# A change to a kernel

A Trainium2 kernel in raw Bass. Each change is traced through the code before it is run; then its result is given, and at the end why.

## The inputs

From the reference program:

~~~python
kernel_name = 'mk_decoder_preln_d1_seqx_r4_e0f460'
~~~

The reference program's inputs, by name, type and shape:

~~~text
x: float32 [16, 256, 512]
ctx_2048: float32 [16, 256, 512]
L0_attn_q_w: float32 [512, 512]
L0_attn_q_b: float32 [512]
L0_attn_k_w: float32 [512, 512]
L0_attn_k_b: float32 [512]
L0_attn_v_w: float32 [512, 512]
L0_attn_v_b: float32 [512]
L0_attn_o_w: float32 [512, 512]
L0_attn_o_b: float32 [512]
L0_xattn_ssm_kernel: float32 [32, 512]
L0_xattn_D: float32 [32]
L0_ffn_w_gate_up: float32 [2816, 512]
L0_ffn_w_down: float32 [512, 1408]
~~~

## The kernel

This version passes the check below. Parts that the changes do not touch are left out, as marked.

~~~python
from contextlib import ExitStack
import concourse.bass as bass
from concourse import mybir
F32 = mybir.dt.float32
F32R = mybir.dt.float32r
F16 = mybir.dt.float16
BF16 = mybir.dt.bfloat16
ALU = mybir.AluOpType
ACT = mybir.ActivationFunctionType
AX_X = mybir.AxisListType.X
P = 128
B, S, D = 16, 256, 512
TT, DT = S // P, D // P
H, HD = 16, 32
# ... lines 15 to 21 left out
LT = D // P
# ... lines 23 to 27 left out
TAPS = D + P
I_FF = 1408
CH = [(0, 512), (512, 512), (1024, 384)]
IT = I_FF // P
QMAX, EPS_Q = 127.0, 1e-8
FAR = 3.0e38
UP = 64.0
MAGIC = 1.5 * 2.0 ** 23
def reached(eng, sem, value):
    if not isinstance(value, int) or value > 0:
        eng.wait_ge(sem, value)
def shifted(tile, n, d0, nd):
# ... lines 40 to 43 left out
    return bass.AP(ap.tensor, ap.offset + d0 * HB, dims)
def alone(eng, sem):
    eng.wait_ge(sem, 1)
# ... lines 47 to 50 left out
JOBS0 = ([("X", m, 0, 0, 0) for m in range(TT)] + [("QK", m, 0, 0, 0) for m in range(DT)]
         + [("V", m, 0, 0, 0) for m in range(TT)] + [("X", m, 1, 0, 0) for m in range(TT)]
         + [("V", m, 1, 0, 0) for m in range(TT)])
# ... lines 54 to 56 left out
def round_jobs(i):
    return [j for j in ROUND if not isinstance(i, int) or 0 <= i + j[2] < B and (i, j[0]) != (0, "V")]
def count_before(i, size):
    if isinstance(i, int):
# ... lines 61 to 66 left out
def first_bank(i):
    return jobs_before(i if isinstance(i, int) else LOOP0) % G
def x_before(i):
    n_o = 2 if not isinstance(i, int) or i > 1 else 0
    return jobs_before(i) - n_o
def decoder(nc, x, ctxr, kerpad, dvec, wqT, wkT, wvT, woT, bq, bk, bv, bo, w1, w2, eye, anti, mask, out):
    x1d = nc.dram_tensor("x_after_attention", (B, S, D), F32, kind="Internal").ap()
    kvd = nc.dram_tensor("kv_pairs", (NQ, P, 2 * PM * PAIRS * HB), F16, kind="Internal").ap()
    tapd = nc.dram_tensor("taps", (NH, 2, TAPS), F16, kind="Internal").ap()
    with ExitStack() as top:
        eye_f = top.enter_context(nc.sbuf_tensor("eye_f", [P, P], F32))
        eye_b = top.enter_context(nc.sbuf_tensor("eye_b", [P, P], BF16))
        w_raw = [top.enter_context(nc.sbuf_tensor(f"w_raw{p}", [P, DT, D], F32)) for p in range(2)]
        with ExitStack() as ctx:
            attention(nc, ctx, x, wqT, wkT, wvT, woT, bq, bk, bv, bo, w1, eye, mask, x1d, eye_f, eye_b, w_raw,
                      ctxr, kerpad, dvec, kvd, tapd)
        with ExitStack() as ctx:
            mixer(nc, ctx, x1d, kvd, tapd, w1, w2, out, eye_f, eye_b, w_raw)
def attention(nc, ctx, x, wqT, wkT, wvT, woT, bq, bk, bv, bo, w1, eye, mask, x1d, eye_f, eye_b, w_raw,
              ctxr, kerpad, dvec, kvd, tapd):
    sb = lambda n, s, d: ctx.enter_context(nc.sbuf_tensor(n, s, d))
    ps = lambda n, s, d: ctx.enter_context(nc.psum_tensor(n, s, d))
    sem = lambda n: ctx.enter_context(nc.semaphore(n))
    w_hi = [sb(f"w{n}_hi", [P, DT, D], F16) for n in "qkvo"]
    w_lo = [sb(f"w{n}_lo", [P, DT, D], F16) for n in "qkvo"]
    mask_f = sb("mask_f", [P, S], F32)
    masked = [sb(f"masked{p}", [P, PCOL], F32) for p in range(2)]
    bq_s, bk_s = sb("bq_s", [P, DT], F32), sb("bk_s", [P, DT], F32)
    bv_b, bo_b = sb("bv_b", [P, D], F32), sb("bo_b", [P, D], F32)
    half_neg = sb("half_neg", [P, TT], F32)
# ... lines 97 to 104 stand in the diff
    mv = sb("mv", [P, TT, 2], F32)
    var_e = sb("var_e", [P, TT], F32)
    rstd = sb("rstd", [P, TT], F32)
    xT_hi = [sb(f"xT_hi{p}", [P, DT, S], F16) for p in range(2)]
    xT_lo = [sb(f"xT_lo{p}", [P, DT, S], F16) for p in range(2)]
    q_hi, q_lo = sb("q_hi", [P, DT, S], F16), sb("q_lo", [P, DT, S], F16)
    k_hi, k_lo = sb("k_hi", [P, DT, S], F16), sb("k_lo", [P, DT, S], F16)
    q_st = [sb(f"q_st{p}", [3 * HD, HPT, DT, S], F16) for p in range(2)]
    k_st = [sb(f"k_st{p}", [3 * HD, HPT, DT, S], F16) for p in range(2)]
    v_hi = [sb(f"v_hi{p}", [P, TT, H, VP], F16) for p in range(2)]
    v_lo = [sb(f"v_lo{p}", [P, TT, H, VP], F16) for p in range(2)]
    negmax = sb("negmax", [P, 2, TT], F32)
# ... lines 117 to 119 left out
    rsum = sb("rsum", [P, 2, TT, HPT], F32)
    att = [sb(f"att{p}", [P, TT, D], F32) for p in range(2)]
    aT_hi = sb("aT_hi", [P, TT, DT, P], F16)
    aT_lo = sb("aT_lo", [P, TT, DT, P], F16)
# ... lines 124 to 142 left out
    x_loaded = sem("x_loaded")
# ... lines 144 to 147 left out
    rstd_done = sem("rstd_done")
    raw_stats = sem("raw_stats")
    xn_done = sem("xn_done")
# ... lines 151 to 171 left out
        sem(n) for n in ("taps_in", "taps_made", "taps_high", "taps_low", "taps_stored"))
    has = lambda jobs, name: any(j[0] == name for j in jobs)
    his = lambda jobs, k: sum(j[0] != "O" for j in jobs[:k])
    SMALLS = [(bq_raw[:], bq), (bk_s[:], bk), (mask_f[:, S - P:], mask), (bv_b[:], bv.broadcast_to([P, D])), (bo_b[:], bo.broadcast_to([P, D]))]
    SMALL = len(SMALLS)
    def stack_parts(p):
        for j in range(HPT):
            rows = slice(HD * j, HD * j + HD)
            for r, (q, k) in enumerate(((q_hi, k_hi), (q_hi, k_lo), (q_lo, k_hi))):
                yield q_st[p][HD * r:HD * r + HD, j], q[rows]
                yield k_st[p][HD * r:HD * r + HD, j], k[rows]
    with nc.Block() as block:
        @block.sync
        def _(sp):
# ... lines 186 to 192 stand in the diff
            def stack(i, p, before):
                alone(sp, started)
                sp.wait_ge(g_free, before)
                for dst, src in stack_parts(p):
                    sp.dma_start(dst, src).then_inc(stacked, 16)
            def residual(i):
                sp.dma_start(x_res[:], x[bass.ds(i, 1)].rearrange("a (t p) d -> p (a t) d", p=P)).then_inc(res_loaded, 16)
            def store(i, done):
                alone(sp, started)
                sp.wait_ge(g_free, done)
                sp.dma_start(x1d[bass.ds(i, 1)].rearrange("a (t p) d -> p (a t) d", p=P), x_out[:]).then_inc(x_stored, 16)
            def load_ctx(i, k):
                alone(sp, started)
                reached(sp, kv_made, i * 4 + k - 1)
                sp.dma_start(c_in[k % 2][:], ctxr[bass.ds(i * 2 + k // 2, 1), :, PM * (k % 2):PM * (k % 2) + PM, :]
                             .rearrange("h p m c -> p (h m) c")).then_inc(ctx_in[k % 2], 16)
            def store_pairs(i, k):
                alone(sp, started)
                sp.wait_ge(kv_low, i * 4 + k + 1)
                sp.dma_start(kvd[bass.ds(i * 4 + k, 1)].rearrange("q p c -> p (q c)"),
# ... lines 213 to 220 left out
            sp.dma_start(tap_f[:, 0:D], kerpad[:, 0, :]).then_inc(taps_in, 16)
            sp.dma_start(tap_f[:, D:D + P - 1], kerpad[:, P - 1, D - P + 1:D]).then_inc(taps_in, 16)
# ... lines 223 to 226 left out
            def body(i, p):
                jobs = round_jobs(i)
                first, last = isinstance(i, int) and i == 0, isinstance(i, int) and i == B - 1
# ... lines 230 to 253 left out
            for g in range(2):
                sp.dma_start(w_raw[g][:], w1[g * DT * P:(g + 1) * DT * P].rearrange("(t p) d -> p t d", p=P)).then_inc(ahead_in, 16)
# ... lines 256 to 269 left out
        def _(pool):
# ... lines 271 to 274 left out
            def norm(i):
                pool.wait_ge(stats_done, i + 1)
                nc.gpsimd.tensor_tensor(var_e[:], mv[:, :, 1], eps[:], ALU.add).then_inc(var_done, 1)
                pool.wait_ge(var_done, i + 1)
                nc.gpsimd.tensor_tensor(rstd[:], var_e[:], half_neg[:], ALU.pow).then_inc(rstd_done, 1)
            def value_bias(i, p, g):
                pool.wait_ge(att_done, i * HPT + g + 1)
                a = att[p][:, :, g * P:(g + 1) * P]
                nc.gpsimd.tensor_tensor(a, a, bv_b[:, None, g * P:(g + 1) * P].broadcast_to([P, TT, P]),
                                        ALU.add).then_inc(attb_done, 1)
            def pairs(i, k):
# ... lines 286 to 288 left out
                nc.gpsimd.tensor_tensor(f[:, :, 0:4 * w].rearrange("p m (d c) -> p m d c", d=4),
                                        c[:, :, None, 0:w].broadcast_to([P, PM, 4, w]), shifted(c, PM, 0, 4), ALU.mult)
                nc.gpsimd.tensor_tensor(f[:, :, 4 * w:], c[:, :, 0:w // 2], c[:, :, w // 2:w], ALU.mult).then_inc(kv_made, 1)
# ... lines 292 to 301 left out
            def body(i, p):
                jobs = round_jobs(i)
                first = isinstance(i, int) and i == 0
                if has(jobs, "O"):
                    value_bias(i - 1, 1 - p, HPT - 1)
                    pool.wait_ge(res_loaded, i * 16)
                    nc.gpsimd.tensor_tensor(x_res[:], x_res[:], bo_b[:, None, :].broadcast_to([P, TT, D]),
# ... lines 309 to 333 left out
            nc.gpsimd.tensor_tensor(x_res[:], x_res[:], bo_b[:, None, :].broadcast_to([P, TT, D]),
                                    ALU.add).then_inc(res_biased, 1)
        @block.tensor
        def _(pe):
# ... lines 338 to 347 left out
            def job(i, p, n, k, jobs, step, bank, x_done):
# ... lines 349 to 351 left out
                if name == "X":
                    pe.wait_ge(xn_done, (i + off) * TT + m + 1)
                    for t in range(DT):
                        mm = nc.tensor.transpose(bank[:, t * P:(t + 1) * P], x_n[:, m, t * P:(t + 1) * P], eye_f[:])
# ... lines 356 to 386 left out
            def scores(hn, h, p):
                reached(pe, max_done, hn - 1)
# ... lines 389 to 393 left out
            def turn(hn, h):
                pe.wait_ge(exp_done, hn + 1)
                reached(pe, plo_done, hn - 1)
# ... lines 397 to 399 left out
            def values(hn, h, gn, p):
                pe.wait_ge(plo_done, hn + 1)
# ... lines 402 to 414 left out
            for k, j in enumerate(JOBS0):
# ... lines 416 to 419 left out
                job(0, 0, k, k, JOBS0, 0, g_ps[k % G], TT)
            pe.wait_ge(w_split, 4)
            pe.wait_ge(small_done, 1)
            def body(i, p):
                jobs, n0, bank0 = round_jobs(i), jobs_before(i), first_bank(i)
                first = isinstance(i, int) and i == 0
                pe.wait_ge(stacked, (i + 1) * (24 * 16))
                for s in range(H):
                    hn = i * H + s
                    scores(hn, s, p)
                    if s >= 2 or not first:
                        turn(hn - 2, (s - 2) % H)
# ... lines 432 to 438 left out
                    if s >= 3 or not first:
                        values(hn - 3, (s - 3) % H, i * HPT + (s - 3) // HPT, p if s >= 3 else 1 - p)
# ... lines 441 to 447 left out
            for s in (H, H + 1, H + 2):
                hn = (B - 1) * H + s
                if s < H + 2:
                    turn(hn - 2, s - 2)
                values(hn - 3, s - 3, (B - 1) * HPT + (s - 3) // HPT, 1)
# ... lines 453 to 456 left out
        def _(act):
            def high(i, p, n, job, bank):
# ... lines 459 to 463 left out
                if name == "X":
                    ins = nc.scalar.copy(xT_hi[q][:, :, m * P:(m + 1) * P], bank[:].rearrange("p (t c) -> p t c", t=DT))
                if name == "A":
                    ins = nc.scalar.copy(aT_hi[:, m], bank[:].rearrange("p (t c) -> p t c", t=DT))
                if name == "QK":
                    if m == 0:
                        reached(act, stacked, (i + off) * (24 * 16))
                    nc.scalar.activation(q_hi[:, m, :], bank[:, 0:S], ACT.Identity, bias=bq_s[:, m:m + 1])
                    ins = nc.scalar.activation(k_hi[:, m, :], bank[:, S:2 * S], ACT.Identity, bias=bk_s[:, m:m + 1])
                if name == "V":
                    ins = nc.scalar.copy(v_hi[q][:, m, :, 0:HD], bank[:].rearrange("p (h c) -> p h c", h=H))
                ins.then_inc(g_hi, 1)
            def exps(hn, h):
                act.wait_ge(max_done, hn + 1)
                reached(act, t_full, hn - 1)
                for t, (at, w) in enumerate(((0, P), (P, S))):
                    ins = nc.scalar.activation(prob[h % 2][:, at:at + w], masked[h % 2][:, at:at + w], ACT.Exp,
                                               bias=negmax[:, h % 2, t:t + 1], scale=-1.0)
                ins.then_inc(exp_done, 1)
            def prob_high(hn, h):
                act.wait_ge(t_full, hn + 1)
                reached(act, pv_done, hn - 1)
# ... lines 486 to 490 left out
            def weights_high(n):
# ... lines 492 to 494 left out
                else:
                    nc.scalar.activation(w_hi[n][:], raw[n], ACT.Copy, scale=UP).then_inc(w_hi_done, 1)
# ... lines 497 to 505 left out
            for k, j in enumerate(JOBS0):
                if k == TT:
# ... lines 508 to 512 left out
            def body(i, p):
                jobs, n0, bank0 = round_jobs(i), jobs_before(i), first_bank(i)
                for s in range(H + 1):
                    hn = i * H + s
# ... lines 517 to 519 left out
                    if s < H:
                        if s >= 2 or not (isinstance(i, int) and i == 0):
                            prob_high(hn - 2, (s - 2) % H)
                        exps(hn, s)
                    if s == PAIRS_HIGH[3] and not (isinstance(i, int) and i == 0):
# ... lines 525 to 535 left out
            for s in (H, H + 1):
                prob_high((B - 1) * H + s - 2, s - 2)
# ... lines 538 to 542 left out
        def _(dve):
            def low(i, p, n, job, bank, h):
                name, m, off, _, _ = job
                q = (p + off) % 2
                if name == "O":
# ... lines 548 to 550 left out
                    nc.vector.scalar_tensor_tensor(out=x_out[:, m, :], in0=bank[:], scalar=1.0 / UP, in1=x_res[:, m, :],
                                                   op0=ALU.mult, op1=ALU.add).then_inc(g_free, 1)
                    return
                dve.wait_ge(g_hi, h + 1)
                if name == "X":
                    ins = nc.vector.tensor_tensor(xT_lo[q][:, :, m * P:(m + 1) * P], bank[:].rearrange("p (t c) -> p t c", t=DT),
                                                  xT_hi[q][:, :, m * P:(m + 1) * P], ALU.subtract)
                if name == "A":
                    ins = nc.vector.tensor_tensor(aT_lo[:, m], bank[:].rearrange("p (t c) -> p t c", t=DT),
                                                  aT_hi[:, m], ALU.subtract)
                if name == "QK":
                    nc.vector.scalar_tensor_tensor(out=q_lo[:, m, :], in0=bank[:, 0:S], scalar=bq_s[:, m:m + 1],
                                                   in1=q_hi[:, m, :], op0=ALU.add, op1=ALU.subtract)
                    ins = nc.vector.scalar_tensor_tensor(out=k_lo[:, m, :], in0=bank[:, S:2 * S], scalar=bk_s[:, m:m + 1],
                                                         in1=k_hi[:, m, :], op0=ALU.add, op1=ALU.subtract)
                if name == "V":
                    ins = nc.vector.tensor_tensor(v_lo[q][:, m, :, 0:HD], bank[:].rearrange("p (h c) -> p h c", h=H),
                                                  v_hi[q][:, m, :, 0:HD], ALU.subtract)
                ins.then_inc(g_free, 1)
            def row_stats(i):
                dve.wait_ge(x_loaded, 16 * (i + 1))
                for t in range(TT):
                    ins = nc.vector.bn_stats(stats[:, t, :], x_in[:, t, :])
                ins.then_inc(raw_stats, 1)
                alone(dve, raw_stats)
                dve.wait_ge(raw_stats, i + 1)
                for t in range(TT):
                    ins = nc.vector.bn_aggr(mv[:, t, :], stats[:, t, :])
                ins.then_inc(stats_done, 1)
            def normalise(i, after):
# ... lines 581 to 587 stand in the diff
                    if not isinstance(count, int):
                        dve.lower_val(count)
                alone(dve, small_done)
                dve.wait_ge(s_full, hn + 1)
                reached(dve, exp_done, hn - 1)
                for t, (at, w) in enumerate(((0, P), (P, S))):
                    ins = nc.vector.tensor_tensor_reduce(masked[h % 2][:, at:at + w], s_ps[h % 2][:, at:at + w], mask_f[:, S - w:S],
                                                         -1.0, FAR, ALU.add, ALU.min, negmax[:, h % 2, t:t + 1])
                ins.then_inc(max_done, 1)
            def prob_low(hn, h):
                dve.wait_ge(phi_done, hn + 1)
                nc.vector.tensor_tensor(pT_lo[h % 2][:], t_ps[h % 2][:, 0:PCOL], pT_hi[h % 2][:],
                                        ALU.subtract).then_inc(plo_done, 1)
            def divide(gn, g, p):
                dve.wait_ge(pv_done, (gn + 1) * HPT)
                o = o_ps[:, 0:TT * HPT * VW].rearrange("p (t h c) -> p t h c", t=TT, h=HPT)
# ... lines 604 to 606 left out
                for t in range(TT):
                    ins = nc.vector.tensor_tensor(
                        att[p][:, t, g * P:(g + 1) * P].rearrange("p (h c) -> p h c", h=HPT), o[:, t, :, 0:HD],
                        rsum[:, g % 2, t, :].unsqueeze(2).broadcast_to([P, HPT, HD]), ALU.mult)
                ins.then_inc(att_done, 1)
            def weights_low(n):
                dve.wait_ge(w_hi_done, n + 1)
                if n < 2:
                    nc.vector.tensor_tensor(w_lo[n][:], raw[n], w_hi[n][:], ALU.subtract).then_inc(w_split, 1)
                else:
# ... lines 617 to 622 stand in the diff
            dve.wait_ge(w_in[0], 16)
            nc.vector.tensor_scalar(raw[0], raw[0], SCALE, None, ALU.mult).then_inc(wq_scaled, 1)
            normalise(0, 0)
            weights_low(0)
            weights_low(1)
            dve.wait_ge(small_done, 1)
            for k, j in enumerate(JOBS0):
                if k == TT:
                    row_stats(1)
                    normalise(1, TT)
                    weights_low(2)
                low(0, 0, k, j, g_ps[k % G], k)
            weights_low(3)
            def body(i, p):
                jobs, n0, h0, bank0 = round_jobs(i), jobs_before(i), hi_before(i), first_bank(i)
# ... lines 638 to 648 stand in the diff
                    if s < H and (s >= 2 or not first):
                        prob_low(hn - 2, (s - 2) % H)
                    if s == 8 and has(jobs, "X"):
                        row_stats(i + 2)
                    if s == 10 and has(jobs, "X"):
                        normalise(i + 2, x_before(i))
            for i in range(LOOP0):
                body(i, i % 2)
# ... lines 657 to 661 left out
            for s in (H, H + 1):
                prob_low((B - 1) * H + s - 2, s - 2)
# ... lines 664 to 666 left out
                low(B, 0, n0 + k, j, g_ps[(n0 + k) % G], h0 + his(JOBS_END, k))
def mixer(nc, ctx, x1d, kvd, tapd, w1, w2, out, eye_f, eye_b, w_raw):
    sb = lambda n, s, d: ctx.enter_context(nc.sbuf_tensor(n, s, d))
    ps = lambda n, s, d: ctx.enter_context(nc.psum_tensor(n, s, d))
    sem = lambda n: ctx.enter_context(nc.semaphore(n))
    OT1, OT2 = w1.shape[0] // P, w2.shape[0] // P
    w1T = sb("w1T", [P, DT, 2 * I_FF], BF16)
    w2T = sb("w2T", [P, IT, D], BF16)
# ... lines 675 to 682 stand in the diff
    x_r = sb("x_r", [P, D], F32)
    kv = [sb(f"kv{p}", [P, 2, 2, PM, PAIRS * HB], F16) for p in range(2)]
    toep = [sb(f"toep{p}", [P, 2, D], F16) for p in range(2)]
    started = sem("started")
# ... lines 687 to 704 stand in the diff
        alone(sp, started)
        reached(sp, xq_done, h - 1)
        for half in range(2):
            sp.dma_start(x_ln[p][half * 64:half * 64 + 64, :], tokens(x1d, h, half)).then_inc(ln_loaded[p], 16)
    def load_conv(sp, h, p):
        alone(sp, started)
        reached(sp, y_full, (h - 1) * LT)
        taps = tapd[bass.ds(h, 1)]
        windows = bass.AP(taps.tensor, taps.offset, [[1, P], [TAPS, 2], [1, D]])
        sp.dma_start(toep[p][:], windows).then_inc(toep_loaded[p], 16)
        alone(sp, started)
        sp.dma_start(kv[p][:].rearrange("p g a m c -> p g (a m c)"),
                     kvd[bass.ds(h * 2, 2)].rearrange("g p c -> p g c")).then_inc(kv_loaded[p], 16)
    def load_res(sp, h):
        alone(sp, started)
        reached(sp, x2_done, h)
        for half in range(2):
            sp.dma_start(x_r[half * 64:half * 64 + 64, :], tokens(x1d, h, half)).then_inc(res_in, 16)
    def first_loads(sp):
        sp.sem_inc(started, 1)
        load_prep(sp, 0, 0)
# ... lines 726 to 735 stand in the diff
    tree4 = sb("tree4", [P, 2, 4 * HJ * HB], F32)
    tree2 = sb("tree2", [P, 2, 2 * HJ * HB], F32)
# ... lines 738 to 744 stand in the diff
    amax, vmax, v_rec, x_mul = (sb(n, [P, 1], F32) for n in ("amax", "vmax", "v_rec", "x_mul"))
    sx = [sb(f"sx{p}", [P, 1], F32) for p in range(2)]
    xiT = sb("xiT", [P, DT, P], BF16)
    gate = sb("gate", [P, I_FF], F32)
    silu = sb("silu", [P, I_FF], F32)
    up = sb("up", [P, I_FF], F32)
    hid = sb("hid", [P, I_FF], F32)
    hid_t = sb("hid_t", [P, I_FF], F32)
# ... lines 753 to 760 stand in the diff
    y_out = sb("y_out", [P, D], F32)
    y_ps = [ps(f"y_ps{p}", [P, 2, 512], F32) for p in range(2)]
    f_ps = [ps(f"f_ps{p}", [P, 512], F32) for p in range(2)]
    a_ps = ps("a_ps", [P, 512], F32)
    b_ps = ps("b_ps", [P, 1024], BF16)
    TURN = [(f_ps[1][:].bitcast(BF16), 8, IT - 8), (b_ps[:], 0, 8)]
    def rounds(eng, body):
# ... lines 768 to 774 left out
    live = lambda h, loop: loop or (isinstance(h, int) and 0 <= h < NH)
    with nc.Block() as block:
        @block.sync
        def _(sp):
            def body(r, p, loop=False):
# ... lines 780 to 783 left out
                if live(r, loop) and not (isinstance(r, int) and r == 0):
                    load_res(sp, r)
                if live(r - 3, loop):
                    alone(sp, started)
# ... lines 788 to 793 left out
        def _(pe):
            def conv(h, p, lt, halves=(0, 1)):
# ... lines 796 to 800 left out
                for half in halves:
                    dst = y_ps[lt % 2][:, half, 0:PAIRS * HB]
                    for mt in range(lt + 1):
                        taps, c = slice((lt - mt) * P, (lt - mt + 1) * P), kv[p][:, mt // 2]
# ... lines 805 to 817 left out
            def mixed(h, p):
                pe.wait_ge(yT_done, (h + 1) * LT)
                reached(pe, down_done, h - 2)
                pe.wait_ge(qt_done, h + 2 if not (isinstance(h, int) and h == NH - 1) else NH)
# ... lines 822 to 824 left out
            def hidden_turned(h, part):
# ... lines 826 to 828 left out
                else:
                    pe.wait_ge(xiT_done, min(h + 2, NH) if isinstance(h, int) else h + 2)
# ... lines 831 to 834 left out
            def tokens_turned(h):
                pe.wait_ge(xi_done, h + 1)
# ... lines 837 to 840 left out
            def gate_up(h, c, sides=(0, 1)):
                at, w = CH[c]
                if c == 0 and sides[0] == 0:
                    pe.wait_ge(xiT_done, h + 1)
                for side, free in ((side, (gate_done, up_done)[side]) for side in sides):
# ... lines 846 to 848 left out
                    for t in range(DT):
                        mm = nc.tensor.matmul(f_ps[side][:, 0:w], xiT[:, t, :], w1T[:, t, side * I_FF + at:side * I_FF + at + w],
                                              start=t == 0, stop=t == DT - 1)
                    mm.then_inc(f_full, 1)
            def project_down(h, part):
                pe.wait_ge(hiT_done, h * 2 + part + 1)
                t0, n = TURN[part][1:]
                if part == 0:
                    pe.wait_ge(x2_done, min(h + 3, NH) if isinstance(h, int) else h + 3)
                    reached(pe, down_done, h)
                for t in range(t0, t0 + n):
                    mm = nc.tensor.matmul(a_ps[:], hiT[:, t, :], w2T[:, t, :], start=t == TURN[0][1], stop=t == 7)
# ... lines 861 to 863 left out
            def body(r, p, loop=False):
                conv_live, ffn_live, down_live = live(r, loop), live(r - 2, loop), live(r - 3, loop)
                if conv_live:
                    conv(r, p, 0)
                if ffn_live:
# ... lines 869 to 876 left out
                if ffn_live:
# ... lines 878 to 881 left out
                if ffn_live:
# ... lines 883 to 885 left out
                if ffn_live:
# ... lines 887 to 895 left out
                if conv_live:
                    conv(r, p, 3, (1,))
            rounds(pe, body)
        @block.scalar
        def _(act):
            def normalise(h, p):
                act.wait_ge(shift2_done, h + 1)
# ... lines 903 to 910 stand in the diff
                act.wait_ge(xt_done, h + 1)
                reached(act, xi_full, h)
                nc.scalar.activation(x_i[:], x_t[:], ACT.Copy, bias=-MAGIC).then_inc(xi_done, 1)
            def round_hidden(h):
                def scaled(c):
                    at, w = CH[c]
                    if c == 0:
                        act.wait_ge(shi_done, h + 1)
                    nc.scalar.activation(hid_t[:, at:at + w], hid[:, at:at + w], ACT.Copy, bias=MAGIC,
                                         scale=sh_inv[:, 0:1]).then_inc(ht_done, 1)
                def whole(c):
                    at, w = CH[c]
                    act.wait_ge(ht_done, h * 3 + c + 1)
                    reached(act, hi_full, h * 2 - 1 if c == 2 else h * 2)
                    nc.scalar.activation(hid_i[:, at:at + w], hid_t[:, at:at + w], ACT.Copy, bias=-MAGIC).then_inc(hi_done, 1)
# ... lines 926 to 936 left out
            def queries_out(h, p):
# ... lines 938 to 940 left out
                for a in range(2):
                    nc.scalar.copy(qT[p][:, :, a, 0:64], q[:, :, a])
                    ins = nc.scalar.copy(qT[p][:, :, a, 64:96], q[:, :, a, 0:32])
                ins.then_inc(qt_done, 1)
            def tokens_out(h):
                act.wait_ge(xi_full, h + 1)
                reached(act, f_full, h * 6)
                nc.scalar.copy(xiT[:], b_ps[:, 0:D].rearrange("p (t c) -> p t c", t=DT)).then_inc(xiT_done, 1)
            def silus(h, p, c):
                at, w = CH[c]
                act.wait_ge(gate_done, h * 3 + c + 1)
                reached(act, hid_done, h * 3 + c - 2)
                nc.scalar.activation(silu[:, at:at + w], gate[:, at:at + w], ACT.Silu, scale=sx[p][:, 0:1]).then_inc(silu_done, 1)
            normalise(0, 0)
            queries_out(0, 0)
            def hold(h, p):
                reached(act, out_done, h)
                act.wait_ge(x2_done, h + 1)
                nc.scalar.copy(x2_held[:], x2[p][:]).then_inc(hold_done, 1)
            def body(r, p, loop=False):
                ffn_live = live(r - 2, loop)
# ... lines 962 to 964 left out
                if ffn_live:
# ... lines 966 to 968 left out
                if ffn_live:
# ... lines 970 to 972 left out
                if ffn_live:
# ... lines 974 to 980 left out
                if ffn_live:
# ... lines 982 to 985 left out
        def _(pool):
            def inv_std(done, h, mv, var, var_done, rstd, rstd_done):
                pool.wait_ge(done, h + 1)
                nc.gpsimd.tensor_tensor(var[:], mv[:, 1:2], eps2[:], ALU.add).then_inc(var_done, 1)
                pool.wait_ge(var_done, h + 1)
                nc.gpsimd.tensor_tensor(rstd[:], var[:], half_neg2[:], ALU.pow).then_inc(rstd_done, 1)
# ... lines 992 to 1004 left out
                pool.wait_ge(down_done, h + 1)
                pool.wait_ge(hold_done, h + 1)
                reached(pool, out_stored, h * 32)
                nc.gpsimd.tensor_tensor(y_out[:], down[:], x2_held[:], ALU.add).then_inc(out_done, 1)
            def hiddens(h, c):
                at, w = CH[c]
                pool.wait_ge(silu_done, h * 3 + c + 1)
# ... lines 1012 to 1026 stand in the diff
                if live(r + 1, loop):
                    first_norm(r + 1)
                if conv_live:
                    tree(r, p, 0)
# ... lines 1031 to 1037 stand in the diff
                if conv_live:
                    tree(r, p, 1)
                if ffn_live:
                    hiddens(r - 2, 2)
                if live(r - 3, loop):
                    outs(r - 3)
                if conv_live:
                    tree(r, p, 2)
# ... lines 1046 to 1048 left out
        def _(dve):
            def stats(x, st, st_done):
                nc.vector.bn_stats(st[:], x[:]).then_inc(st_done, 1)
            def aggregate(h, st, st_done, mv, mv_done):
                count = h + 1
                if not isinstance(h, int):
                    dve.lower_val(count)
                alone(dve, st_done)
                dve.wait_ge(st_done, count)
                nc.vector.bn_aggr(mv[:], st[:]).then_inc(mv_done, 1)
            def ln_stats(h, p):
                dve.wait_ge(ln_loaded[p], 16 * (h + 2 - p))
                stats(x_ln[p], st2, st2_done)
            def products(h, p, lt):
# ... lines 1063 to 1070 left out
                nc.vector.tensor_tensor(o[:, :, 0:4 * w].rearrange("p a (d c) -> p a d c", d=4), y4,
                                        shifted(q, 2, 0, 4), ALU.mult)
# ... lines 1073 to 1075 left out
                nc.vector.tensor_tensor(bass.AP(ap.tensor, ap.offset + 33 * HB, dims), y4[:, :, 1:4, :],
                                        q[:, :, None, 0:w].broadcast_to([P, 2, 3, w]), ALU.mult)
                y5 = y[:, :, 4 * w:4 * w + w // 2]
                nc.vector.tensor_tensor(o_slots[:, :, 32:60:9, :], y5.rearrange("p a (i b) -> p a i b", b=HB),
                                        q[:, :, w // 2:w].rearrange("p a (i b) -> p a i b", b=HB), ALU.mult)
                nc.vector.tensor_tensor(o[:, :, 60 * HB:], y5, q[:, :, 0:w // 2], ALU.mult).then_inc(prod_done, 1)
            def hidden_max(h, c):
                at, w = CH[c]
# ... lines 1084 to 1097 stand in the diff
            def second_residual(h, p):
                dve.wait_ge(yt_full, h + 1)
                dve.wait_ge(res_in, 32 * (h + 1))
                reached(dve, hold_done, h - 1)
                nc.vector.tensor_tensor(x2[p][:], a_ps[:], x_r[:], ALU.add).then_inc(x2_done, 1)
            def token_max(h):
                dve.wait_ge(xc_done, h + 1)
                nc.vector.tensor_reduce(amax[:], x_c[:], AX_X, ALU.max, apply_absolute_value=True).then_inc(amax_done, 1)
# ... lines 1106 to 1119 stand in the diff
                nc.vector.scalar_tensor_tensor(out=down[:], in0=a_ps[:], scalar=sh[:, 0:1], in1=s2_b[:],
                                               op0=ALU.mult, op1=ALU.mult).then_inc(down_done, 1)
            def gates_scaled(h, c):
                at, w = CH[c]
                dve.wait_ge(f_full, h * 6 + 2 * c + 1)
                reached(dve, silu_done, h * 3 + c - 2)
                nc.vector.tensor_tensor(gate[:, at:at + w], f_ps[0][:, 0:w], s1_b[:, at:at + w], ALU.mult).then_inc(gate_done, 1)
            def ups_scaled(h, c):
                at, w = CH[c]
                dve.wait_ge(f_full, h * 6 + 2 * c + 2)
                reached(dve, hid_done, h * 3 + c - 2)
                nc.vector.tensor_tensor(up[:, at:at + w], f_ps[1][:, 0:w], s1_b[:, I_FF + at:I_FF + at + w],
                                        ALU.mult).then_inc(up_done, 1)
            ln_stats(0, 0)
            aggregate(0, st2, st2_done, mv2, mv2_done)
            def body(r, p, loop=False):
                conv_live, ffn_live = live(r, loop), live(r - 2, loop)
# ... lines 1137 to 1140 left out
                if ffn_live:
                    gates_scaled(r - 2, 0)
                if live(r + 1, loop):
                    aggregate(r + 1, st2, st2_done, mv2, mv2_done)
# ... lines 1145 to 1148 left out
                if ffn_live:
                    ups_scaled(r - 2, 0)
                if live(r - 1, loop):
                    dve.wait_ge(x2_done, r)
                    stats(x2[1 - p], st3, st3_done)
                if ffn_live:
                    gates_scaled(r - 2, 1)
                if live(r - 1, loop):
                    aggregate(r - 1, st3, st3_done, mv3, mv3_done)
                if ffn_live:
                    ups_scaled(r - 2, 1)
                    hidden_max(r - 2, 0)
                if live(r - 1, loop):
                    token_max(r - 1)
                if live(r - 3, loop):
                    down_scaled(r - 3)
# ... lines 1165 to 1189 stand in the diff
        ps = lambda n, s, d: ctx.enter_context(nc.psum_tensor(n, s, d))
        sem = lambda n: ctx.enter_context(nc.semaphore(n))
        n_all, n_ahead = OT1 + OT2, 2 * DT
        units = [(n, 2) for n in range(0, OT1, 2)] + [(n, 1) for n in range(OT1, n_all)]
        is1 = lambda u: units[u][0] < OT1
        pieces = [(u, b, nb) for u in range(len(units)) for b, nb in (((0, 8),) if is1(u) else ((0, 8), (8, IT - 8)))]
        first_piece = [min(k for k, q in enumerate(pieces) if q[0] == u) for u in range(len(units))] + [len(pieces)]
        loads = [(n_ahead, 2), (n_ahead + 2, 4), (n_ahead + 6, OT1 - n_ahead - 6), (OT1, 2), (OT1 + 2, OT2 - 2)]
        raw1 = sb("raw1", [P, OT1 - n_ahead, D], F32)
# ... lines 1199 to 1203 left out
        wmax, scale, inv = (sb(n, [P, n_all], F32) for n in ("wmax", "scale", "inv"))
# ... lines 1205 to 1212 left out
        width = lambda u: 2 * D if is1(u) else I_FF
# ... lines 1214 to 1219 left out
        def w1_halves(u, q):
            n = units[u][0]
            return (turn_ps[q % 4][:].rearrange("p (k t c) -> p k t c", k=2, t=DT),
                    w1T[:, :, n * P:(n + 2) * P].rearrange("p t (k c) -> p k t c", k=2))
        with nc.Block() as block:
            @block.sync
            def _(sp):
                for g, (n, k) in enumerate(loads):
                    src, n0 = (w1, n) if n < OT1 else (w2, n - OT1)
                    sp.dma_start(raw(n, k), src[n0 * P:(n0 + k) * P].rearrange("(t p) d -> p t d", p=P)).then_inc(loaded[g], 16)
                first_loads(sp)
            @block.gpsimd
# ... lines 1232 to 1239 stand in the diff
                    reached(pool, spread, u - 1)
                    for c in range(k):
                        ins = nc.gpsimd.tensor_scalar(diag[u % 2][:, c * P:(c + 1) * P], eye_f[:], scale[:, n + c:n + c + 1], None, ALU.mult)
                    ins.then_inc(diag_done, 1)
            @block.vector
            def _(dve):
                def take(u):
                    n = units[u][0]
                    for q in range(first_piece[u], first_piece[u + 1]):
                        _, b, nb = pieces[q]
                        dve.wait_ge(turned, q + 1)
                        if is1(u):
                            src, dst = w1_halves(u, q)
                            ins = nc.vector.tensor_copy(dst[:, 0], src[:, 0])
                        else:
                            src = turn_ps[q % 4][:, 0:nb * P].rearrange("p (t c) -> p t c", t=nb)
                            ins = nc.vector.tensor_copy(w2T[:, b:b + nb, (n - OT1) * P:(n - OT1 + 1) * P], src)
                        ins.then_inc(taken, 1)
# ... lines 1258 to 1262 left out
                for u, (n, k) in enumerate(units):
                    cols = slice(n, n + k)
# ... lines 1265 to 1267 left out
                    nc.vector.tensor_reduce(wmax[:, cols], raw(n, k), AX_X, ALU.max, apply_absolute_value=True).then_inc(max_done, 1)
# ... lines 1269 to 1273 left out
                    nc.vector.tensor_scalar(scale[:, cols], wmax[:, cols], 1.0 / QMAX, EPS_Q, ALU.mult, ALU.max).then_inc(scale_done, 1)
                    dve.wait_ge(scale_done, u + 1)
                    nc.vector.reciprocal(inv[:, cols], scale[:, cols]).then_inc(inv_done, 1)
# ... lines 1277 to 1280 left out
            def _(act):
                def spread_copy(u):
                    n, k = units[u]
                    act.wait_ge(spread, u + 1)
                    dst = s1_b[:, n * P:(n + k) * P] if is1(u) else s2_b[:, (n - OT1) * P:(n - OT1 + 1) * P]
                    nc.scalar.activation(dst, sc_ps[u % 2][:, 0:k * P], ACT.Copy, scale=1.0 if is1(u) else 1.0 / QMAX).then_inc(spread_out, 1)
                for u, (n, k) in enumerate(units):
# ... lines 1288 to 1290 left out
                    for c in range(k):
                        ins = nc.scalar.activation(rows[u % 2][:, c * w:(c + 1) * w], raw(n + c).rearrange("p a d -> p (a d)"), ACT.Copy,
                                                   bias=MAGIC, scale=inv[:, n + c:n + c + 1])
                    ins.then_inc(row_done, 1)
# ... lines 1295 to 1318 left out
def kernel(**inputs):
# ... lines 1320 to 1329 left out
    toep = np.stack([pad[:, p + 1:p + 1 + D] for p in range(P)], axis=1)
    cols = lambda v: np.ascontiguousarray(v.reshape(DT, P).T)
    arrays = {
# ... lines 1333 to 1335 left out
        "bv": a["L0_attn_v_b"].reshape(1, D), "bo": a["L0_attn_o_b"].reshape(1, D),
        "w1": a["L0_ffn_w_gate_up"], "w2": a["L0_ffn_w_down"],
# ... lines 1338 to 1343 left out
    out = nc.dram_tensor("out_0", (B, S, D), F32, kind="ExternalOutput").ap()
# ... lines 1345 to 1347 left out
~~~

## The check

Each version is built for the chip and then run in the instruction-level simulator with its race detector on. The run must end, and the outputs must be finite and agree with the reference within bounds. A version can fail by a data race, a semaphore race, a deadlock, NaN or inf, wrong values, a read of memory that it has not written, or a refusal by the build. The simulator fills memory that was never written with NaN and refuses most reads of bytes that still belong to an earlier tile.

## Change 1, to the kernel above

~~~diff
--- before.py
+++ after.py
@@ -97,8 +97,10 @@
     eps = sb("eps", [P, TT], F32)
     raw = [w_raw[n % 2][:] for n in range(4)]
     bq_raw = sb("bq_raw", [P, DT], F32)
-    x_in = sb("x_in", [P, TT, D], F32)
-    x_n = sb("x_n", [P, TT, D], F32)
+    x_in_odd = sb("x_in", [P, TT * D + 1], F32)
+    x_n_odd = sb("x_n", [P, TT * D + 1], F32)
+    x_in = x_in_odd[:, 0:TT * D].rearrange("p (t d) -> p t d", t=TT)
+    x_n = x_n_odd[:, 0:TT * D].rearrange("p (t d) -> p t d", t=TT)
     x_res = sb("x_res", [P, TT, D], F32)
     x_out = sb("x_out", [P, TT, D], F32)
     stats = sb("stats", [P, TT, 6], F32)
@@ -186,7 +188,7 @@
             def load(i):
                 alone(sp, started)
                 reached(sp, xn_done, i * TT)
-                sp.dma_start(x_in[:], x[bass.ds(i, 1)].rearrange("a (t p) d -> p (a t) d", p=P)).then_inc(x_loaded, 16)
+                sp.dma_start(x_in, x[bass.ds(i, 1)].rearrange("a (t p) d -> p (a t) d", p=P)).then_inc(x_loaded, 16)
             def load_weights(n, w):
                 reached(sp, w_split, n - 1)
                 sp.dma_start(raw[n], w.rearrange("(t p) o -> p t o", p=P)).then_inc(w_in[n], 16)
@@ -581,7 +583,8 @@
                 dve.wait_ge(rstd_done, i + 1)
                 reached(dve, g_full, after)
                 for t in range(TT):
-                    nc.vector.tensor_scalar(x_n[:, t, :], x_in[:, t, :], mv[:, t, 0:1], rstd[:, t:t + 1],
+                    odd = slice(t * D, t * D + D + 1)
+                    nc.vector.tensor_scalar(x_n_odd[:, odd], x_in_odd[:, odd], mv[:, t, 0:1], rstd[:, t:t + 1],
                                             ALU.subtract, ALU.mult).then_inc(xn_done, 1)
             def maxima(hn, h):
                 for count in (hn + 1, hn - 1):
@@ -617,6 +620,7 @@
                     nc.vector.scalar_tensor_tensor(out=w_lo[n][:], in0=raw[n], scalar=UP, in1=w_hi[n][:],
                                                    op0=ALU.mult, op1=ALU.subtract).then_inc(w_split, 1)
             nc.vector.memset(half_neg[:], -0.5)
+            nc.vector.memset(x_in_odd[:, TT * D:], 0.0)
             nc.vector.memset(mask_f[:, 0:S - P], 0.0)
             nc.vector.memset(eps[:], EPS_LN)
             row_stats(0)
@@ -638,11 +642,11 @@
                 first = isinstance(i, int) and i == 0
                 for s in range(H + 1):
                     hn = i * H + s
-                    if s < H:
-                        maxima(hn, s)
                     if s % HPT == 3 and (s > 3 or not first):
                         g = (s // HPT - 1) % HPT
                         divide(i * HPT + s // HPT - 1, g, p if s > 3 else 1 - p)
+                    if s < H:
+                        maxima(hn, s)
                     for k, j in enumerate(jobs):
                         if j[4] == s - 1:
                             low(i, p, n0 + k, j, g_ps[(bank0 + k) % G], h0 + his(jobs, k))
@@ -675,8 +679,6 @@
     s1_b = sb("s1_b", [P, 2 * I_FF], F32)
     s2_b = sb("s2_b", [P, D], F32)
     half_neg2 = sb("half_neg2", [P, 1], F32)
-    minus_one = sb("minus_one", [P, 1], F32)
-    least = sb("least", [P, 1], F32)
     eps2 = sb("eps2", [P, 1], F32)
     tokens = lambda t, h, half: t[half * HB:(half + 1) * HB, bass.ds(h * HJ, HJ), :].rearrange("b i d -> i b d")
     x_ln = [sb(f"x_ln{p}", [P, D], F32) for p in range(2)]
@@ -687,18 +689,18 @@
     ln_loaded, kv_loaded, toep_loaded = ([sem(f"{n}{p}") for p in range(2)] for n in ("ln_loaded", "kv_loaded", "toep_loaded"))
     res_in = sem("res_in")
     st2_done, mv2_done, var2_done, rstd2_done, xq_done = (sem(n) for n in ("st2_done", "mv2_done", "var2_done", "rstd2_done", "xq_done"))
-    neg2_done, shift2_done = sem("neg2_done"), sem("shift2_done")
+    shift2_done = sem("shift2_done")
     qt_full, qt_done = sem("qt_full"), sem("qt_done")
     y_full, prod_done = sem("y_full"), sem("prod_done")
     t4_done, t2_done, yT_done = sem("t4_done"), sem("t2_done"), sem("yT_done")
     yt_full, x2_done, hold_done = sem("yt_full"), sem("x2_done"), sem("hold_done")
     st3_done, mv3_done, var3_done, rstd3_done = (sem(n) for n in ("st3_done", "mv3_done", "var3_done", "rstd3_done"))
-    nm_done, xc_done, amax_done, vmax_done, vrec_done, sx_done, xmul_done, xt_done, xi_done = (
-        sem(n) for n in ("nm_done", "xc_done", "amax_done", "vmax_done", "vrec_done", "sx_done", "xmul_done", "xt_done", "xi_done"))
+    xc_done, amax_done, vmax_done, vrec_done, sx_done, xmul_done, xt_done, xi_done = (
+        sem(n) for n in ("xc_done", "amax_done", "vmax_done", "vrec_done", "sx_done", "xmul_done", "xt_done", "xi_done"))
     xi_full, xiT_done = sem("xi_full"), sem("xiT_done")
     f_full, gate_done, silu_done, up_done, hid_done = (sem(n) for n in ("f_full", "gate_done", "silu_done", "up_done", "hid_done"))
-    hmax3_done, sh_done, shr_done, shi_done = (
-        sem(n) for n in ("hmax3_done", "sh_done", "shr_done", "shi_done"))
+    hmax3_done, hmax_done, sh_done, shr_done, shi_done = (
+        sem(n) for n in ("hmax3_done", "hmax_done", "sh_done", "shr_done", "shi_done"))
     ht_done, hi_done, hi_full, hiT_done = sem("ht_done"), sem("hi_done"), sem("hi_full"), sem("hiT_done")
     d_full, down_done, out_done, out_stored = sem("d_full"), sem("down_done"), sem("out_done"), sem("out_stored")
     def load_prep(sp, h, p):
@@ -726,10 +728,10 @@
         load_conv(sp, 0, 0)
         load_prep(sp, 1, 1)
         load_res(sp, 0)
-    ffn_weights(nc, w1, w2, w1T, w2T, s1_b, s2_b, half_neg2, minus_one, least, eps2,
+    ffn_weights(nc, w1, w2, w1T, w2T, s1_b, s2_b, half_neg2, eps2,
                 eye_f, eye_b, w_raw, OT1, OT2, first_loads)
     st2, mv2, var2, rstd2 = sb("st2", [P, 6], F32), sb("mv2", [P, 2], F32), sb("var2", [P, 1], F32), sb("rstd2", [P, 1], F32)
-    neg2, shift2 = sb("neg2", [P, 1], F32), sb("shift2", [P, 1], F32)
+    shift2 = sb("shift2", [P, 1], F32)
     x_q = sb("x_q", [P, D], F32)
     qT = [sb(f"qT{p}", [P, LT, 2, WRAP * HB], F32) for p in range(2)]
     prod = [sb(f"prod{p}", [P, 2, HJ * HJ * HB], F32) for p in range(2)]
@@ -738,7 +740,6 @@
     yT = [sb(f"yT{p}", [P, LT, P], F32) for p in range(2)]
     x2 = [sb(f"x2_{p}", [P, D], F32) for p in range(2)]
     st3, mv3, var3, rstd3 = sb("st3", [P, 6], F32), sb("mv3", [P, 2], F32), sb("var3", [P, 1], F32), sb("rstd3", [P, 1], F32)
-    neg_mean = sb("neg_mean", [P, 1], F32)
     x_c = sb("x_c", [P, D], F32)
     x_t = sb("x_t", [P, D], F32)
     x_i = sb("x_i", [P, D], BF16)
@@ -753,8 +754,7 @@
     hid_i = sb("hid_i", [P, I_FF], BF16)
     hiT = sb("hiT", [P, IT, P], BF16)
     hmax3 = sb("hmax3", [P, len(CH)], F32)
-    sh3 = [sb(f"sh{c}", [P, 1], F32) for c in range(len(CH))]
-    sh = sh3[-1]
+    hmax, sh = sb("hmax", [P, 1], F32), sb("sh", [P, 1], F32)
     sh_rec, sh_inv = sb("sh_rec", [P, 1], F32), sb("sh_inv", [P, 1], F32)
     x2_held = sb("x2_held", [P, D], F32)
     down = sb("down", [P, D], F32)
@@ -903,8 +903,8 @@
                 reached(act, qt_full, h)
                 nc.scalar.activation(x_q[:], x_ln[p][:], ACT.Identity, bias=shift2[:, 0:1], scale=rstd2[:, 0:1]).then_inc(xq_done, 1)
             def center(h, p):
-                act.wait_ge(nm_done, h + 1)
-                nc.scalar.activation(x_c[:], x2[p][:], ACT.Identity, bias=neg_mean[:, 0:1]).then_inc(xc_done, 1)
+                act.wait_ge(mv3_done, h + 1)
+                nc.scalar.activation(x_c[:], x2[p][:], ACT.Identity, bias=mv3[:, 0:1], scale=-1.0).then_inc(xc_done, 1)
             def round_tokens(h):
                 act.wait_ge(xmul_done, h + 1)
                 nc.scalar.activation(x_t[:], x_c[:], ACT.Copy, bias=MAGIC, scale=x_mul[:, 0:1]).then_inc(xt_done, 1)
@@ -1012,15 +1012,10 @@
                 pool.wait_ge(up_done, h * 3 + c + 1)
                 reached(pool, ht_done, h * 3 + c - 2)
                 nc.gpsimd.tensor_tensor(hid[:, at:at + w], silu[:, at:at + w], up[:, at:at + w], ALU.mult).then_inc(hid_done, 1)
-            def negate_mean(h):
-                pool.wait_ge(mv3_done, h + 1)
-                nc.gpsimd.tensor_tensor(neg_mean[:], mv3[:, 0:1], minus_one[:], ALU.mult).then_inc(nm_done, 1)
             def first_norm(h):
                 inv_std(mv2_done, h, mv2, var2, var2_done, rstd2, rstd2_done)
-                nc.gpsimd.tensor_tensor(neg2[:], mv2[:, 0:1], minus_one[:], ALU.mult).then_inc(neg2_done, 1)
                 pool.wait_ge(rstd2_done, h + 1)
-                pool.wait_ge(neg2_done, h + 1)
-                nc.gpsimd.tensor_tensor(shift2[:], neg2[:], rstd2[:], ALU.mult).then_inc(shift2_done, 1)
+                nc.gpsimd.tensor_scalar(shift2[:], mv2[:, 0:1], rstd2[:, 0:1], -1.0, ALU.mult, ALU.mult).then_inc(shift2_done, 1)
             first_norm(0)
             def body(r, p, loop=False):
                 conv_live, ffn_live = live(r, loop), live(r - 2, loop)
@@ -1031,7 +1026,6 @@
                 if ffn_live:
                     hiddens(r - 2, 0)
                 if live(r - 1, loop):
-                    negate_mean(r - 1)
                     inv_std(mv3_done, r - 1, mv3, var3, var3_done, rstd3, rstd3_done)
                 if ffn_live:
                     hiddens(r - 2, 1)
@@ -1084,14 +1078,12 @@
                 dve.wait_ge(hid_done, h * 3 + c + 1)
                 nc.vector.tensor_reduce(hmax3[:, c:c + 1], hid[:, at:at + w], AX_X, ALU.max,
                                         apply_absolute_value=True).then_inc(hmax3_done, 1)
-            def hidden_most(h, p, c):
-                dve.wait_ge(hmax3_done, 3 * h + c + 1)
-                reached(dve, sh_done, 3 * h + c)
-                so_far = least if c == 0 else sh3[c - 1]
-                nc.vector.scalar_tensor_tensor(out=sh3[c][:], in0=hmax3[:, c:c + 1], scalar=sx[p][:, 0:1], in1=so_far[:],
-                                               op0=ALU.mult, op1=ALU.max).then_inc(sh_done, 1)
             def hidden_scale(h, p):
-                dve.wait_ge(sh_done, 3 * (h + 1))
+                dve.wait_ge(hmax3_done, 3 * (h + 1))
+                nc.vector.tensor_reduce(hmax[:], hmax3[:], AX_X, ALU.max).then_inc(hmax_done, 1)
+                dve.wait_ge(hmax_done, h + 1)
+                nc.vector.tensor_scalar(sh[:], hmax[:], sx[p][:, 0:1], QMAX * EPS_Q, ALU.mult, ALU.max).then_inc(sh_done, 1)
+                dve.wait_ge(sh_done, h + 1)
                 nc.vector.reciprocal(sh_rec[:], sh[:]).then_inc(shr_done, 1)
                 dve.wait_ge(shr_done, h + 1)
                 nc.vector.tensor_scalar(sh_inv[:], sx[p][:], sh_rec[:, 0:1], QMAX, ALU.mult, ALU.mult).then_inc(shi_done, 1)
@@ -1106,14 +1098,13 @@
             def token_most(h):
                 dve.wait_ge(amax_done, h + 1)
                 dve.wait_ge(rstd3_done, h + 1)
-                nc.vector.scalar_tensor_tensor(out=vmax[:], in0=amax[:], scalar=rstd3[:, 0:1], in1=least[:],
-                                               op0=ALU.mult, op1=ALU.max).then_inc(vmax_done, 1)
+                nc.vector.tensor_scalar(vmax[:], amax[:], rstd3[:, 0:1], QMAX * EPS_Q, ALU.mult, ALU.max).then_inc(vmax_done, 1)
             def token_scale(h, p):
                 dve.wait_ge(vmax_done, h + 1)
                 nc.vector.reciprocal(v_rec[:], vmax[:]).then_inc(vrec_done, 1)
                 nc.vector.tensor_scalar(sx[p][:], vmax[:], 1.0 / QMAX, None, ALU.mult).then_inc(sx_done, 1)
                 dve.wait_ge(vrec_done, h + 1)
-                nc.vector.tensor_scalar(x_mul[:], rstd3[:], v_rec[:, 0:1], QMAX, ALU.mult, ALU.mult).then_inc(xmul_done, 1)
+                nc.vector.tensor_scalar(x_mul[:], rstd3[:], v_rec[:, 0:1], -QMAX, ALU.mult, ALU.mult).then_inc(xmul_done, 1)
             def down_scaled(h):
                 dve.wait_ge(d_full, h + 1)
                 reached(dve, out_done, h)
@@ -1165,25 +1156,21 @@
                 if live(r - 1, loop):
                     token_most(r - 1)
                 if ffn_live:
-                    hidden_most(r - 2, p, 0)
                     gates_scaled(r - 2, 2)
                     ups_scaled(r - 2, 2)
                 if live(r - 1, loop):
                     token_scale(r - 1, 1 - p)
                 if ffn_live:
                     hidden_max(r - 2, 1)
-                if ffn_live:
-                    hidden_most(r - 2, p, 1)
                 if conv_live:
                     products(r, p, 2)
                 if ffn_live:
                     hidden_max(r - 2, 2)
-                    hidden_most(r - 2, p, 2)
                     hidden_scale(r - 2, p)
                 if conv_live:
                     products(r, p, 3)
             rounds(dve, body)
-def ffn_weights(nc, w1, w2, w1T, w2T, s1_b, s2_b, half_neg2, minus_one, least, eps2,
+def ffn_weights(nc, w1, w2, w1T, w2T, s1_b, s2_b, half_neg2, eps2,
                 eye_f, eye_b, w_raw, OT1, OT2, first_loads):
     with ExitStack() as ctx:
         sb = lambda n, s, d: ctx.enter_context(nc.sbuf_tensor(n, s, d))
@@ -1232,8 +1219,6 @@
             def _(pool):
                 nc.gpsimd.memset(ones[:], 1.0).then_inc(ones_set, 1)
                 nc.gpsimd.memset(half_neg2[:], -0.5)
-                nc.gpsimd.memset(minus_one[:], -1.0)
-                nc.gpsimd.memset(least[:], QMAX * EPS_Q)
                 nc.gpsimd.memset(eps2[:], EPS_LN)
                 for u, (n, k) in enumerate(units):
                     pool.wait_ge(scale_done, u + 1)
~~~

### Trace

**Step 1. The diff, hunk by hunk.**
- Buffers: `x_in` and `x_n` become views of `x_in_odd` and `x_n_odd`, [P, 1025] F32.
- `load`: the DMA destination is the view `x_in`.
- `normalise` (attention): each `tensor_scalar` covers 513 columns, `t*D` to `t*D+D`.
- DVE preamble: `memset(x_in_odd[:, 1024:], 0.0)`.
- DVE body: `divide` now precedes `maxima` in a slot.
- Mixer: `minus_one`, `least`, `neg2`, `neg_mean`, `sh3` and semaphores `neg2_done`, `nm_done` go; `hmax`, `sh`, `hmax_done` come.
- ACT `center`: waits `mv3_done`, bias `mv3[:, 0:1]`, scale -1.0.
- Pool: `negate_mean` is removed; `shift2` comes from one `tensor_scalar`.
- DVE: `hidden_most` is folded into `hidden_scale`; `vmax` by `tensor_scalar`; `x_mul` uses `-QMAX`.
- `ffn_weights`: two parameters and two memsets go.

**Step 2. The views.** `x_in` has row step 1025, then [512, 2], [1, 512]. Dim 0 steps exactly one row of the tensor, which the Trainium skill's SBUF page requires for an operand's partitions. All starts are multiples of 4 bytes. Uses such as `x_in[:, t, :]` and `x_n[:, m, t * P:...]` index the view as before. Growth is 8 bytes per partition before padding; the full sum cannot be formed from the printed lines.

**Step 3. Column 1024.** Who writes it before `normalise(0, 0)` with t=1 reads 512..1024? The memset does, on DVE. The load writes 0..1023 only. Between memset and read, `row_stats(0)` issues `bn_stats ... then_inc(raw_stats, 1)`, and DVE waits `raw_stats` 1. That increment belongs to a later DVE instruction than the memset, on a FIFO engine, and two `bn_stats`, the wait and two `bn_aggr` lie between. The byte is defined. `x_n` column 1024 becomes 0-based garbage, finite, and no view reaches it.

**Step 4. Column 512, read side.** At t=0 the input window is 0..512, whose last column is token row 1's first value, loaded by the same DMA under `x_loaded` 16(i+1). It is finite. The next load waits `xn_done` i*TT, after both instructions of the previous i, so the extra read is covered.

**Step 5. Column 512, write side.** Instruction t=0 writes x_n column 512 with row tile 0's statistics; t=1 then writes column 512 with the right ones. No wait stands between. Could the first value survive, or could the two be unordered? Both are on VectorE, a strict FIFO. The VectorE page says the next op does not start until the eight-stage pipe empties. Its warning is about a read after a write on the same engine, which can be stale. Here the second instruction reads `x_in_odd`, `mv` and `rstd`, none written by the first. The pair is write after write only, so the later write should stand. Whether the race detector asks for a semaphore there is not settled by a printed line; this risk stays open.

**Step 6. Other readers of column 512.** PE for m=0 waits `xn_done` i*2+1 and reads 0..511, so the stray write is outside its operand. For m=1 it waits i*2+2, after t=1. Could t=0 of the next normalise hit a transpose still reading row tile 1? `reached(dve, g_full, after)` stands before both instructions. For i=1 `after` is TT=2, the first two X jobs of JOBS0. In the loop it is `x_before(i)`, which already protected t=1's write to column 512.

**Step 7. Divide before maxima: a cycle?** At i=0, s=7, `divide` waits `pv_done` 4, meaning values of head 3. PE issues those in slot 6, after scores(6), which needs `max_done` 5, and turn(4), which needs `exp_done` 5. DVE slots 0..6 give `max_done` 7 and `plo_done` 5. Nothing asks for maxima(7). At s=3 in a middle trip, head 16i-1 is issued in PE slot 2; DVE has done maxima through slot 2. At s=15, head 11 is PE slot 14. The jobs' `low` calls stood after `divide` before too, so no `g_free` is newly delayed. No cycle appears.

**Step 8. What divide touches.** `o_ps` is guarded by `pv_done`. `att[p]` at s=7 last served trip i-2, whose A transposes were consumed by `low` with `g_hi` waits in the trip before. maxima's `s_full` wait is not what covered it. The `rsum` lines are left out.

**Step 9. center.** The new reader of `mv3` is ACT. Could DVE overwrite `mv3` early? `aggregate(r, st3...)` comes a round after `token_max(r - 1)`, which waits `xc_done` h+1; center(h) has finished. Forward order is `mv3_done` h+1. Value: x_c = mean - x2; the absolute maximum is unchanged, and x_mul carries -QMAX, so x_t gets (x - mean) times positive factors. The sign is restored.

**Step 10. Pool shift2.** mean * rstd2 * -1.0 equals the old value up to sign-exact operations. Pool waits `rstd2_done` h+1 on its own write; the removed `neg2_done` wait guarded only `neg2`. The ACT release `shift2_done` still follows the last `mv2` read, as it did. A Pool `tensor_scalar` with a [P,1] scalar already exists in `diag`; the immediate second scalar is the form DVE uses.

**Step 11. hidden_scale.** Three `hmax3` increments per h, wait 3(h+1); reduce [P,3] to `hmax`; wait h+1; `sh = max(hmax * sx[p], QMAX*EPS_Q)`; wait `sh_done` h+1; reciprocal; wait `shr_done`. sx is nonnegative, so maximum then scale equals the old running maximum. `sx[p]` was written in round r-1 by `token_scale(r-2, ...)`. `sh` for h is written in round h+2 and read by `down_scaled(h)` in round h+3, before `hidden_scale(h+1)` at that round's end. hid, ht and ups waits are unchanged.

**Step 12. token_most and names.** `amax_done` and `rstd3_done` waits stay; the floor is the same constant. No printed line still uses `least`, `minus_one`, `neg_mean` or `nm_done`. Semaphores fall by one.

**Step 13. Weighing.** Mixer rewrites and the reorder close. The riskiest new access is the doubled write of x_n column 512. It closes on VectorE's in-order issue with drained pipe, and on PE's `xn_done` wait of (i + off) * TT + m + 1. The remaining chance of failure is a detector objection to that pair, a data race. The expectation is a pass.

Verdict before the run: it passes the check (chance of passing: 73 in 100).

### Result

The version failed with a data race.

~~~text
RaceCondition: Single-core race (core 0)
WRITE(x_n) without proper synchronization with prior op WRITE(x_n) which is DVE instruction #10, but this WRITE is only synchronized with DVE instructions through #8.
Prior Instruction I-4987 : DVE TensorScalarPtr wait:S[rstd_done]>=1 out=[dt.float32@x_n_set:[[1025, 128], [1, 513]]] in=[dt.float32@x_in_set:[[1025, 128], [1, 513]], dt.float32@mv_set:[[4, 128], [1, 1]], dt.float32@rstd_set:[[2, 128], [1, 1]]] op0=AluOpType.subtract reverse0=False op1=AluOpType.mult reverse1=False apply_transpose=False is_tensor_scalar_addr=False is_scalar_tensor_tensor=False is_tensor_tensor_scan=False negate_second_output=False  update:S[xn_done]++1
Current Instruction I-4988 : DVE TensorScalarPtr out=[dt.float32@x_n_set+512:[[1025, 128], [1, 513]]] in=[dt.float32@x_in_set+512:[[1025, 128], [1, 513]], dt.float32@mv_set+2:[[4, 128], [1, 1]], dt.float32@rstd_set+1:[[2, 128], [1, 1]]] op0=AluOpType.subtract reverse0=False op1=AluOpType.mult reverse1=False apply_transpose=False is_tensor_scalar_addr=False is_scalar_tensor_tensor=False is_tensor_tensor_scan=False negate_second_output=False  update:S[xn_done]++1
~~~

## Trying a fix

Step 5 found the pair. I-4987 and I-4988 are `normalise`'s two writes, `[1, 513]` at offsets 0 and 512 of `x_n`, sharing column 512. Prior #10 is t=0; `rstd_done` covers only through #8, the second `bn_aggr`. A repair must order them or separate their columns; a pad per row removes the overlap.

~~~diff
--- before.py
+++ after.py
@@ -98,8 +98,8 @@
     raw = [w_raw[n % 2][:] for n in range(4)]
     bq_raw = sb("bq_raw", [P, DT], F32)
-    x_in_odd = sb("x_in", [P, TT * D + 1], F32)
-    x_n_odd = sb("x_n", [P, TT * D + 1], F32)
-    x_in = x_in_odd[:, 0:TT * D].rearrange("p (t d) -> p t d", t=TT)
-    x_n = x_n_odd[:, 0:TT * D].rearrange("p (t d) -> p t d", t=TT)
+    x_in_odd = sb("x_in", [P, TT, D + 1], F32)
+    x_n_odd = sb("x_n", [P, TT, D + 1], F32)
+    x_in = x_in_odd[:, :, 0:D]
+    x_n = x_n_odd[:, :, 0:D]
     x_res = sb("x_res", [P, TT, D], F32)
     x_out = sb("x_out", [P, TT, D], F32)
@@ -584,6 +584,5 @@
                 reached(dve, g_full, after)
                 for t in range(TT):
-                    odd = slice(t * D, t * D + D + 1)
-                    nc.vector.tensor_scalar(x_n_odd[:, odd], x_in_odd[:, odd], mv[:, t, 0:1], rstd[:, t:t + 1],
+                    nc.vector.tensor_scalar(x_n_odd[:, t, :], x_in_odd[:, t, :], mv[:, t, 0:1], rstd[:, t:t + 1],
                                             ALU.subtract, ALU.mult).then_inc(xn_done, 1)
             def maxima(hn, h):
@@ -621,5 +620,5 @@
                                                    op0=ALU.mult, op1=ALU.subtract).then_inc(w_split, 1)
             nc.vector.memset(half_neg[:], -0.5)
-            nc.vector.memset(x_in_odd[:, TT * D:], 0.0)
+            nc.vector.memset(x_in_odd[:, :, D:], 0.0)
             nc.vector.memset(mask_f[:, 0:S - P], 0.0)
             nc.vector.memset(eps[:], EPS_LN)
~~~

The two 513-column outputs now occupy 0..512 and 513..1025, so nothing is written twice between waits. The memset defines both pads of `x_in_odd`, and the load misses them. Each buffer gains 4 bytes per partition. The memset's pad now lies between the load's rows; `value_bias` and `divide` already interleave strided rows of `att` in this way, so exact footprints are likely. A fault hidden in the mixer or the moved `divide` is the larger risk. Chance of passing: 80 in 100.

The patched version passed the check.

The run confirms that separate pads satisfy the race detector; the patched version was not run on a chip. It cures the fault: the two outputs share no column, and no wait is added. The 513-column width, the moved `divide` and the mixer rewrite stay. It gives up 4 more bytes per partition in each buffer and the contiguous rows. The run tested all the hunks together, so none is proven alone. No other printed place needs mending.

## Why change 1 failed

The message shows the rule for two DVE instructions: the race detector wants their overlapping writes ordered, by a wait or an explicit drain, even on an in-order queue. The matmuls of one accumulation group, as in `gate_up`, write one PSUM region with no wait between them and pass, so the rule is not to be read onto those. The wait at t=0 is over before t=0 writes, so it cannot cover that write, and DVE never awaits `xn_done` between the two. Before the change the tiles `x_n[:, t, :]` were disjoint, which is what protected the unwaited pair.

Chip harm is unclear. The Trainium skill's VectorE page describes the drain as a start-to-start gap and no data-visibility fence, and adds that a next op that is not held starts earlier; the failures it reports there are of a read after a write.

The trace in hindsight. Step 5 went wrong. It found the exact pair, "No wait stands between", then argued that "The pair is write after write only, so the later write should stand", and left the detector's view open. Step 13 named the pair as the riskiest access but closed it on "in-order issue with drained pipe". Step 5 also took it that the second instruction waits for the pipe to empty. Both instructions start every operand in the same quadrant, so by the VectorE page's model the second is not held and may start earlier.

The printed code pointed the other way. `row_stats` puts `alone(dve, raw_stats)` and a `wait_ge` between dependent DVE instructions, and `hidden_scale` waits on `hmax_done`, `sh_done` and `shr_done`, all DVE's own.

Step 6 protects PE only if `xn_done` at 2 means that t=1's value is the last in column 512, the very order in doubt. In the patched version that question does not arise, since t=0 writes its extra value into a pad that no transpose reads.

To carry over. When a slice is widened in a loop of same-engine instructions off TensorE, compute each trip's last and next first column. If two writes share a column, look for a semaphore wait or an explicit drain between them, and do not take queue order or the VectorE's own per-op drain for one.
